# A change to a kernel

A Trainium2 kernel in Tile for eight cores. Each change is traced through the code before it is run; then its result is given, and at the end why.

## The inputs

From the reference program:

~~~python
kernel_name = 'mk_flamingo_gated_d1_seqx_r8_024e00'
~~~

The reference program's inputs, by name, type and shape, before any split over the cores:

~~~text
x: bfloat16 [32, 56, 128]
ctx_1024: bfloat16 [32, 1500, 128]
g_xattn: bfloat16 [1]
g_ffn: bfloat16 [1]
L0_xattn_Wq: bfloat16 [128, 1024]
L0_xattn_Wk: bfloat16 [128, 1024]
L0_xattn_Wv: bfloat16 [128, 1024]
L0_xattn_Wo: bfloat16 [1024, 128]
L0_ffn_gamma1: bfloat16 [128]
L0_ffn_Wq: bfloat16 [128, 128]
L0_ffn_bq: bfloat16 [128]
L0_ffn_Wdown: bfloat16 [128, 64]
L0_ffn_bdown: bfloat16 [64]
L0_ffn_Wup: bfloat16 [64, 256]
L0_ffn_bup: bfloat16 [256]
L0_ffn_Wo: bfloat16 [128, 128]
L0_ffn_bo: bfloat16 [128]
L0_ffn_gamma2: bfloat16 [128]
L0_ffn_Wg: bfloat16 [128, 8]
L0_ffn_bg: bfloat16 [8]
L0_ffn_We: bfloat16 [8, 128, 128]
~~~

## The kernel

This version passes the check below.

~~~python
from concourse import mybir
F32 = mybir.dt.float32
BF = mybir.dt.bfloat16
ACTF = mybir.ActivationFunctionType
ALU = mybir.AluOpType
AX = mybir.AxisListType
def input_shard_spec():
    ax = ("core_a", "core_b", "hbm")
    return {"x": (ax, None, None), "ctx_1024": (ax, None, None)}
def kernel(tc, ins, outs):
    nc = tc.nc
    out = outs[0]
    T = 112
    with (
        tc.sbuf_pool(name="sb", bufs=1) as sb,
        tc.psum_pool(name="ps", bufs=8) as ps,
    ):
        def bank(dt=F32):
            return ps.tile([128, 512 if dt == F32 else 1024], dt, name="bank", tag="bank")
        nc.scalar.preload_act_table_set("natural_log_exp_and_others")
        xs = sb.tile([T, 2, 128], BF, name="xs")
        cx = sb.tile([T, 2, 128], BF, name="cx")
        wq = sb.tile([128, 1024], BF, name="wq")
        wk = sb.tile([128, 1024], BF, name="wk")
        wv = sb.tile([128, 1024], BF, name="wv")
        wo = sb.tile([128, 8, 128], BF, name="wo")
        wdn = sb.tile([128, 64], BF, name="wdn")
        wup = sb.tile([64, 256], BF, name="wup")
        fwq = sb.tile([128, 128], BF, name="fwq")
        fwo = sb.tile([128, 128], BF, name="fwo")
        fwe = sb.tile([128, 8, 128], BF, name="fwe")
        fwg = sb.tile([128, 8], BF, name="fwg")
        gam = sb.tile([128, 2], BF, name="gam")
        bdn = sb.tile([64, 1], BF, name="bdn")
        bq_b = sb.tile([T, 128], BF, name="bq_b")
        bup_b = sb.tile([T, 256], BF, name="bup_b")
        bo_b = sb.tile([T, 128], BF, name="bo_b")
        bg_b = sb.tile([T, 8], BF, name="bg_b")
        gg = sb.tile([T, 2], BF, name="gg")
        nc.sync.dma_start(out=xs[:], in_=ins["x"][:, :, :].flatten().rearrange("(t p d) -> p t d", p=T, d=128))
        for b2 in range(2):
            src = ins["ctx_1024"][:, 0:56, :].rearrange("(t b) s d -> b s t d", b=2)[b2]
            nc.scalar.dma_start(out=cx[b2 * 56:b2 * 56 + 56, :, :], in_=src)
        nc.sync.dma_start(out=wk[:], in_=ins["L0_xattn_Wk"][:, :])
        nc.sync.dma_start(out=wq[:], in_=ins["L0_xattn_Wq"][:, :])
        nc.scalar.dma_start(out=wv[:], in_=ins["L0_xattn_Wv"][:, :])
        nc.sync.dma_start(out=wo[:], in_=ins["L0_xattn_Wo"][:, :].rearrange("(h p) d -> p h d", p=128))
        nc.sync.dma_start(out=wdn[:], in_=ins["L0_ffn_Wdown"][:, :])
        nc.sync.dma_start(out=wup[:], in_=ins["L0_ffn_Wup"][:, :])
        nc.sync.dma_start(out=fwq[:], in_=ins["L0_ffn_Wq"][:, :])
        nc.sync.dma_start(out=fwo[:], in_=ins["L0_ffn_Wo"][:, :])
        nc.sync.dma_start(out=fwe[:], in_=ins["L0_ffn_We"][:, :, :].rearrange("e d f -> d e f"))
        nc.sync.dma_start(out=fwg[:], in_=ins["L0_ffn_Wg"][:, :])
        ident = sb.tile([128, 128], BF, name="ident")
        nc.gpsimd.memset(ident[:], 1.0)
        nc.gpsimd.affine_select(out=ident[:], in_=ident[:], pattern=[[-1, 128]], compare_op=ALU.is_equal,
                                fill=0.0, base=0, channel_multiplier=1)
        ctxT = sb.tile([128, 2, 2, 64], BF, name="ctxT")
        nc.gpsimd.memset(ctxT[:], 0.0)
        mask = sb.tile([128, 8, 64], BF, name="mask")
        nc.gpsimd.memset(mask[:], 0.0)
        for b2 in range(2):
            sl = mask[b2 * 64:b2 * 64 + 64, :, :]
            nc.gpsimd.affine_select(out=sl, in_=sl, pattern=[[0, 8], [-1, 64]], compare_op=ALU.is_ge,
                                    fill=-1.0e9, base=0, channel_multiplier=1)
        blk = sb.tile([128, 2], BF, name="blk")
        nc.gpsimd.memset(blk[:], 0.0)
        nc.gpsimd.memset(blk[0:64, 0:1], 1.0)
        nc.gpsimd.memset(blk[64:128, 1:2], 1.0)
        P = sb.tile([128, 2, 8, 2, 64], BF, name="P")
        nc.gpsimd.memset(P[:, :, :, :, 56:64], 0.0)
        def bcast(dst, name, col=None):
            src = ins[name][:].partition_broadcast(T)
            nc.gpsimd.dma_start(out=dst, in_=src)
        bcast(gg[:, 0:1], "g_xattn")
        nc.gpsimd.dma_start(out=gam[:, 0:1], in_=ins["L0_ffn_gamma1"][:].unsqueeze(1))
        nc.gpsimd.dma_start(out=bdn[:], in_=ins["L0_ffn_bdown"][:].unsqueeze(1))
        bcast(bq_b[:], "L0_ffn_bq")
        bcast(bup_b[:], "L0_ffn_bup")
        bcast(bo_b[:], "L0_ffn_bo")
        nc.gpsimd.dma_start(out=gam[:, 1:2], in_=ins["L0_ffn_gamma2"][:].unsqueeze(1))
        bcast(bg_b[:], "L0_ffn_bg")
        bcast(gg[:, 1:2], "g_ffn")
        def stats(src, name):
            st = sb.tile([T, 6], F32, name="st" + name)
            mv = sb.tile([T, 2], F32, name="mv" + name)
            nc.vector.bn_stats(out=st[:], in_=src)
            nc.vector.bn_aggr(out=mv[:], in_=st[:])
            return mv
        def rsqrt(v, n, name):
            l = sb.tile([T, n], F32, name="ln" + name)
            r = sb.tile([T, n], F32, name="rs" + name)
            nc.scalar.activation(out=l[:], in_=v, func=ACTF.Ln)
            nc.scalar.activation(out=r[:], in_=l[:], func=ACTF.Exp, scale=-0.5)
            return r
        xnT = sb.tile([128, 2, T], BF, name="xnT")
        mv1 = [stats(xs[:, t, :], f"a{t}") for t in range(2)]
        var1 = sb.tile([T, 2], F32, name="var1")
        for t in range(2):
            nc.vector.tensor_scalar(out=var1[:, t:t + 1], in0=mv1[t][:, 1:2], scalar1=1e-5, scalar2=None, op0=ALU.add)
        rs1 = rsqrt(var1[:], 2, "a")
        xn = sb.tile([T, 2, 128], BF, name="xn")
        for t in range(2):
            nc.vector.tensor_scalar(out=xn[:, t, :], in0=xs[:, t, :], scalar1=mv1[t][:, 0:1], scalar2=rs1[:, t:t + 1],
                                    op0=ALU.subtract, op1=ALU.mult)
        cps = bank(BF)
        for t in range(2):
            nc.tensor.transpose(cps[:, t * T:(t + 1) * T], cx[:, t, :], ident[0:T, 0:T])
        nc.vector.tensor_copy(out=ctxT[:, :, :, 0:56], in_=cps[:, 0:224].rearrange("p (t b s) -> p t b s", t=2, b=2))
        xps = bank(BF)
        for t in range(2):
            nc.tensor.transpose(xps[:, t * T:(t + 1) * T], xn[:, t, :], ident[0:T, 0:T])
        nc.vector.tensor_copy(out=xnT[:], in_=xps[:, 0:224].rearrange("p (t s) -> p t s", t=2))
        kT = sb.tile([128, 8, 224], BF, name="kT")
        qT = sb.tile([128, 8, 224], BF, name="qT")
        vsb = sb.tile([128, 4, 512], BF, name="vsb")
        eng = [0]
        def evac(o, i):
            if eng[0] % 2 == 0:
                nc.scalar.copy(out=o, in_=i)
            else:
                nc.vector.tensor_copy(out=o, in_=i)
            eng[0] += 1
        for (w, src, dst) in ((wk, ctxT[:, :, :, 0:56], kT), (wq, xnT[:], qT)):
            for g in range(4):
                pb = bank()
                for j in range(2):
                    hp = 2 * g + j
                    nc.tensor.matmul(pb[:, j * 224:(j + 1) * 224], lhsT=w[:, hp * 128:(hp + 1) * 128], rhs=src,
                                     start=True, stop=True)
                evac(dst[:, 2 * g:2 * g + 2, :], pb[:, 0:448].rearrange("p (j n) -> p j n", j=2))
        sc = {}
        negm = sb.tile([128, 2, 2, 8], BF, name="negm")
        for t in range(2):
            for hh in range(2):
                s = bank()
                sc[t, hh] = s
                nc.tensor.matmul(s[:], lhsT=ident[:], rhs=mask[:], start=True, stop=False, skip_group_check=True)
            for hp in range(8):
                for b2 in range(2):
                    b = 2 * t + b2
                    for hh in range(2):
                        h0 = hh * 64
                        nc.tensor.matmul(
                            sc[t, hh][b2 * 64:b2 * 64 + 56, hp * 64:hp * 64 + 56],
                            lhsT=qT[h0:h0 + 64, hp, b * 56:b * 56 + 56],
                            rhs=kT[h0:h0 + 64, hp, b * 56:b * 56 + 56],
                            start=False, stop=False, skip_group_check=True)
            for hh in range(2):
                sv = sc[t, hh][:].rearrange("p (h k) -> p h k", h=8)
                nc.vector.tensor_reduce(out=negm[:, t, hh, :], in_=sv[:, :, 0:56], axis=AX.X, op=ALU.max, negate=True)
                nc.tensor.matmul(sc[t, hh][:], lhsT=ident[:],
                                 rhs=negm[:, t, hh, :].unsqueeze(2).to_broadcast([128, 8, 64]),
                                 start=False, stop=True, skip_group_check=True)
                nc.scalar.activation(out=P[:, t, :, hh, 0:56], in_=sv[:, :, 0:56], func=ACTF.Exp, scale=0.125)
        wv4 = wv[:].rearrange("p (h j v) -> p h j v", h=8, j=2)
        for b in range(4):
            pb = bank()
            for hh in range(2):
                nc.tensor.matmul(pb[hh * 64:hh * 64 + 64, :], lhsT=ctxT[:, b // 2, b % 2, :], rhs=wv4[:, :, hh, :],
                                 start=True, stop=True)
            evac(vsb[:, b, :], pb[:])
        gamf = sb.tile([128, 2], F32, name="gamf")
        nc.vector.tensor_copy(out=gamf[:], in_=gam[:])
        w3 = sb.tile([128, 384], BF, name="w3")
        b3 = sb.tile([T, 384], F32, name="b3")
        pb = bank(BF)
        nc.tensor.transpose(pb[0:64, 0:128], wdn[:], ident[:])
        wdT = sb.tile([64, 128], BF, name="wdT")
        nc.vector.tensor_copy(out=wdT[:], in_=pb[0:64, 0:128])
        pb = bank()
        nc.tensor.matmul(pb[:, 0:256], lhsT=wdT[:], rhs=wup[:], start=True, stop=True)
        kvv = pb[:, 0:256].rearrange("p (g c d) -> p g c d", g=16, c=2)
        nc.vector.tensor_scalar(out=w3[:, 128:256].rearrange("p (g d) -> p g d", g=16), in0=kvv[:, :, 0, :],
                                scalar1=gamf[:, 0:1], scalar2=None, op0=ALU.mult)
        nc.vector.tensor_scalar(out=w3[:, 256:384].rearrange("p (d g) -> p g d", g=16), in0=kvv[:, :, 1, :],
                                scalar1=gamf[:, 0:1], scalar2=None, op0=ALU.mult)
        nc.vector.tensor_scalar(out=w3[:, 0:128], in0=fwq[:], scalar1=gamf[:, 0:1], scalar2=None, op0=ALU.mult)
        pb = bank()
        nc.tensor.matmul(pb[0:T, 0:256], lhsT=bdn[:].to_broadcast([64, T]), rhs=wup[:], start=True, stop=True)
        bkv = pb[0:T, 0:256].rearrange("p (g c d) -> p g c d", g=16, c=2)
        bup4 = bup_b[:].rearrange("p (g c d) -> p g c d", g=16, c=2)
        nc.vector.tensor_copy(out=b3[:, 0:128], in_=bq_b[:])
        nc.vector.tensor_tensor(out=b3[:, 128:256].rearrange("p (g d) -> p g d", g=16), in0=bkv[:, :, 0, :],
                                in1=bup4[:, :, 0, :], op=ALU.add)
        nc.vector.tensor_tensor(out=b3[:, 256:384].rearrange("p (d g) -> p g d", g=16), in0=bkv[:, :, 1, :],
                                in1=bup4[:, :, 1, :], op=ALU.add)
        weg = sb.tile([128, 1024], BF, name="weg")
        wgg = sb.tile([128, 8], BF, name="wgg")
        nc.vector.tensor_scalar(out=weg[:], in0=fwe[:].rearrange("p e f -> p (e f)"), scalar1=gamf[:, 1:2], scalar2=None, op0=ALU.mult)
        nc.vector.tensor_scalar(out=wgg[:], in0=fwg[:], scalar1=gamf[:, 1:2], scalar2=None, op0=ALU.mult)
        tg = sb.tile([T, 2], F32, name="tg")
        nc.vector.tensor_scalar(out=tg[:], in0=gg[:], scalar1=20.0, scalar2=-20.0, op0=ALU.min, op1=ALU.max)
        nc.scalar.activation(out=tg[:], in_=tg[:], func=ACTF.Exp, scale=2.0)
        nc.vector.tensor_scalar(out=tg[:], in0=tg[:], scalar1=1.0, scalar2=None, op0=ALU.add)
        nc.vector.reciprocal(out=tg[:], in_=tg[:])
        nc.vector.tensor_scalar(out=tg[:], in0=tg[:], scalar1=-2.0, scalar2=1.0, op0=ALU.mult, op1=ALU.add)
        PTs = sb.tile([128, 2, 8, 128], BF, name="PTs")
        rr = sb.tile([128, 2, 16], F32, name="rr")
        on = sb.tile([128, 2, 8, 2, 64], BF, name="on")
        oT = sb.tile([128, 2, 8, T], BF, name="oT")
        x1 = sb.tile([T, 2, 128], F32, name="x1")
        fin = sb.tile([T, 2, 128], BF, name="fin")
        for t in range(2):
            pt = bank(BF)
            for hp in range(8):
                nc.tensor.transpose(pt[:, hp * 128:(hp + 1) * 128], P[:, t, hp, :, :].rearrange("p a b -> p (a b)"), ident[:])
            nc.vector.tensor_copy(out=PTs[:, t, :, :], in_=pt[:].rearrange("p (h n) -> p h n", h=8))
            sm = bank()
            for hp in range(8):
                nc.tensor.matmul(sm[:, hp * 2:hp * 2 + 2], lhsT=PTs[:, t, hp, :], rhs=blk[:], start=True, stop=True)
            nc.vector.reciprocal(out=rr[:, t, :], in_=sm[:, 0:16])
            pv = [bank(), bank()]
            for hp in range(8):
                for b2 in range(2):
                    for hh in range(2):
                        h0 = hh * 64
                        nc.tensor.matmul(
                            pv[hh][b2 * 64:b2 * 64 + 64, hp * 64:hp * 64 + 64],
                            lhsT=PTs[h0:h0 + 56, t, hp, b2 * 64:b2 * 64 + 64],
                            rhs=vsb[h0:h0 + 56, 2 * t + b2, hp * 64:hp * 64 + 64],
                            start=True, stop=True)
            r3 = rr[:, t, :].rearrange("p (h j) -> p h j", j=2)
            for hh in range(2):
                nc.vector.tensor_tensor(out=on[:, t, :, hh, :], in0=pv[hh][:].rearrange("p (h v) -> p h v", h=8),
                                        in1=r3[:, :, hh].unsqueeze(2).to_broadcast([128, 8, 64]), op=ALU.mult)
            ot = bank(BF)
            for hp in range(8):
                nc.tensor.transpose(ot[:, hp * 128:(hp + 1) * 128], on[:, t, hp, :, :].rearrange("p a b -> p (a b)"), ident[:])
            nc.scalar.copy(out=oT[:, t, :, :].rearrange("p h (b s) -> p h b s", b=2),
                           in_=ot[:].rearrange("p (h b s) -> p h b s", h=8, b=2)[:, :, :, 0:56])
            ao = bank()
            for hp in range(8):
                nc.tensor.matmul(ao[0:T, 0:128], lhsT=oT[:, t, hp, :], rhs=wo[:, hp, :], start=(hp == 0), stop=(hp == 7))
            nc.vector.scalar_tensor_tensor(out=x1[:, t, :], in0=ao[0:T, 0:128], scalar=tg[:, 0:1], in1=xs[:, t, :],
                                           op0=ALU.mult, op1=ALU.add)
        for t in range(2):
            mv = stats(x1[:, t, :], f"b{t}")
            v2 = sb.tile([T, 2], F32, name=f"v2{t}")
            xc = sb.tile([T, 128], BF, name=f"xc{t}")
            nc.vector.tensor_scalar(out=xc[:], in0=x1[:, t, :], scalar1=mv[:, 0:1], scalar2=None, op0=ALU.subtract)
            nc.vector.tensor_scalar(out=v2[:, 0:1], in0=mv[:, 1:2], scalar1=1.0 + 1e-6, scalar2=1e-11, op0=ALU.mult, op1=ALU.add)
            nc.vector.tensor_scalar(out=v2[:, 1:2], in0=mv[:, 1:2], scalar1=1e-5, scalar2=None, op0=ALU.add)
            rs = rsqrt(v2[:], 2, f"b{t}")
            h0 = sb.tile([T, 128], F32, name=f"h0{t}")
            h0b = sb.tile([T, 128], F32, name=f"h0b{t}")
            nc.gpsimd.tensor_scalar(out=h0[:], in0=x1[:, t, :], scalar1=mv[:, 0:1], scalar2=None, op0=ALU.subtract)
            nc.gpsimd.tensor_scalar(out=h0[:], in0=h0[:], scalar1=rs[:, 1:2], scalar2=None, op0=ALU.mult)
            nc.gpsimd.tensor_tensor(out=h0b[:], in0=h0[:], in1=bo_b[:], op=ALU.add)
            pb = bank(BF)
            nc.tensor.transpose(pb[:, 0:T], xc[:], ident[0:T, 0:T])
            xcT = sb.tile([128, T], BF, name=f"xcT{t}")
            nc.vector.tensor_copy(out=xcT[:], in_=pb[:, 0:T])
            pq = bank()
            nc.tensor.matmul(pq[0:T, 0:384], lhsT=xcT[:], rhs=w3[:], start=True, stop=True)
            qkv = sb.tile([T, 384], BF, name=f"qkv{t}")
            nc.vector.scalar_tensor_tensor(out=qkv[:, 0:256], in0=pq[0:T, 0:256], scalar=rs[:, 0:1], in1=b3[:, 0:256],
                                           op0=ALU.mult, op1=ALU.add)
            nc.vector.scalar_tensor_tensor(out=qkv[:, 256:384], in0=pq[0:T, 256:384], scalar=rs[:, 0:1], in1=b3[:, 256:384],
                                           op0=ALU.mult, op1=ALU.add)
            pr = sb.tile([T, 16, 16, 8], BF, name=f"pr{t}")
            q4 = qkv[:, 0:128].rearrange("p (h d) -> p h d", h=16).unsqueeze(2).to_broadcast([T, 16, 16, 8])
            k4 = qkv[:, 128:256].rearrange("p (g d) -> p g d", g=16).unsqueeze(1).to_broadcast([T, 16, 16, 8])
            nc.vector.tensor_tensor(out=pr[:], in0=q4, in1=k4, op=ALU.mult)
            at = bank()
            prv = pr[:].rearrange("p h g d -> p (h g) d")
            for d in range(8):
                nc.tensor.matmul(at[0:T, 0:256], lhsT=ident[0:T, 0:T], rhs=prv[:, :, d], start=(d == 0), stop=False,
                                 skip_group_check=True)
            av = at[0:T, 0:256].rearrange("p (h g) -> p h g", h=16)
            nm = sb.tile([T, 16], BF, name=f"nm{t}")
            nc.vector.tensor_reduce(out=nm[:], in_=av, axis=AX.X, op=ALU.max, negate=True)
            nc.tensor.matmul(at[0:T, 0:256], lhsT=ident[0:T, 0:T], rhs=nm[:].unsqueeze(2).to_broadcast([T, 16, 16]),
                             start=False, stop=True, skip_group_check=True)
            p2 = sb.tile([T, 16, 16], BF, name=f"p2{t}")
            nc.scalar.activation(out=p2[:], in_=av, func=ACTF.Exp, scale=float(8.0 ** -0.5))
            p4 = p2[:].unsqueeze(2).to_broadcast([T, 16, 8, 16])
            v4 = qkv[:, 256:384].rearrange("p (d g) -> p d g", d=8).unsqueeze(1).to_broadcast([T, 16, 8, 16])
            pr2 = sb.tile([T, 16, 8, 16], BF, name=f"pr2{t}")
            nc.vector.tensor_tensor(out=pr2[:], in0=p4, in1=v4, op=ALU.mult)
            s2 = sb.tile([T, 16], F32, name=f"s2{t}")
            nc.vector.tensor_reduce(out=s2[:], in_=p2[:], axis=AX.X, op=ALU.add)
            nc.vector.reciprocal(out=s2[:], in_=s2[:])
            ov = bank()
            pr2v = pr2[:].rearrange("p h d g -> p (h d) g")
            for g in range(16):
                nc.tensor.matmul(ov[0:T, 0:128], lhsT=ident[0:T, 0:T], rhs=pr2v[:, :, g], start=(g == 0), stop=(g == 15))
            of = sb.tile([T, 16, 8], BF, name=f"of{t}")
            nc.vector.tensor_tensor(out=of[:], in0=ov[0:T, 0:128].rearrange("p (h d) -> p h d", h=16),
                                    in1=s2[:].unsqueeze(2).to_broadcast([T, 16, 8]), op=ALU.mult)
            pb = bank(BF)
            nc.tensor.transpose(pb[:, 0:T], of[:].rearrange("p h d -> p (h d)"), ident[0:T, 0:T])
            ofT = sb.tile([128, T], BF, name=f"ofT{t}")
            nc.vector.tensor_copy(out=ofT[:], in_=pb[:, 0:T])
            px = bank()
            nc.tensor.matmul(px[0:T, 0:128], lhsT=ofT[:], rhs=fwo[:], start=True, stop=True)
            x2b = sb.tile([T, 128], BF, name=f"x2b{t}")
            x2 = sb.tile([T, 128], F32, name=f"x2{t}")
            nc.vector.tensor_tensor(out=x2b[:], in0=px[0:T, 0:128], in1=h0b[:], op=ALU.add)
            nc.vector.tensor_tensor(out=x2[:], in0=px[0:T, 0:128], in1=h0b[:], op=ALU.add)
            pb = bank(BF)
            nc.tensor.transpose(pb[:, 0:T], x2b[:], ident[0:T, 0:T])
            x2T = sb.tile([128, T], BF, name=f"x2T{t}")
            nc.vector.tensor_copy(out=x2T[:], in_=pb[:, 0:T])
            sq = sb.tile([T, 128], BF, name=f"sq{t}")
            ss = sb.tile([T, 1], F32, name=f"ss{t}")
            nc.scalar.activation(out=sq[:], in_=x2[:], func=ACTF.Square, accum_out=ss[:])
            nc.vector.tensor_scalar(out=ss[:], in0=ss[:], scalar1=1.0 / 128, scalar2=1e-6, op0=ALU.mult, op1=ALU.add)
            r2 = rsqrt(ss[:], 1, f"c{t}")
            rg = sb.tile([T, 1], F32, name=f"rg{t}")
            nc.gpsimd.tensor_tensor(out=rg[:], in0=r2[:], in1=tg[:, 1:2], op=ALU.mult)
            res = sb.tile([T, 128], F32, name=f"res{t}")
            nc.gpsimd.tensor_scalar(out=res[:], in0=x2[:], scalar1=tg[:, 1:2], scalar2=None, op0=ALU.mult)
            nc.gpsimd.tensor_tensor(out=res[:], in0=res[:], in1=x1[:, t, :], op=ALU.add)
            pg = bank()
            nc.tensor.matmul(pg[0:T, 0:8], lhsT=x2T[:], rhs=wgg[:], start=True, stop=True)
            pe = [bank(), bank()]
            for j in range(2):
                nc.tensor.matmul(pe[j][0:T, :], lhsT=x2T[:], rhs=weg[:, j * 512:(j + 1) * 512], start=True, stop=True)
            lg = sb.tile([T, 8], F32, name=f"lg{t}")
            nc.vector.scalar_tensor_tensor(out=lg[:], in0=pg[0:T, 0:8], scalar=r2[:], in1=bg_b[:], op0=ALU.mult, op1=ALU.add)
            gm = sb.tile([T, 1], F32, name=f"gm{t}")
            nc.vector.tensor_reduce(out=gm[:], in_=lg[:], axis=AX.X, op=ALU.max, negate=True)
            ge = sb.tile([T, 8], F32, name=f"ge{t}")
            gs = sb.tile([T, 1], F32, name=f"gs{t}")
            nc.scalar.activation(out=ge[:], in_=lg[:], func=ACTF.Exp, bias=gm[:], accum_out=gs[:])
            nc.vector.reciprocal(out=gs[:], in_=gs[:])
            gw = sb.tile([T, 8], F32, name=f"gw{t}")
            nc.vector.tensor_scalar(out=gw[:], in0=ge[:], scalar1=gs[:], scalar2=rg[:], op0=ALU.mult, op1=ALU.mult)
            em = sb.tile([T, 8, 128], BF, name=f"em{t}")
            nc.vector.tensor_tensor(out=em[:, 0:4, :], in0=pe[0][0:T, :].rearrange("p (e f) -> p e f", e=4),
                                    in1=gw[:, 0:4].unsqueeze(2).to_broadcast([T, 4, 128]), op=ALU.mult)
            for e in range(4, 8):
                nc.scalar.activation(out=em[:, e, :], in_=pe[1][0:T, (e - 4) * 128:(e - 3) * 128], func=ACTF.Copy,
                                     scale=gw[:, e:e + 1])
            pf = bank()
            for e in range(8):
                nc.tensor.matmul(pf[0:T, 0:128], lhsT=ident[0:T, 0:T], rhs=em[:, e, :], start=(e == 0), stop=(e == 7))
            nc.vector.tensor_tensor(out=fin[:, t, :], in0=pf[0:T, 0:128], in1=res[:], op=ALU.add)
        every = sb.tile([T, 8, 2, 128], BF, name="every")
        with tc.collective(replica_groups=[list(range(8))], shared_outs=[every[:]], sems=1) as cc:
            (recv,) = cc.sems
            inc = cc.remote_dma_broadcast_einops(every[:], fin[:], remote_sem=recv, repeat="R p t f -> S p R t f")
            cc.wait_inc(recv, inc, acquire=[every[:]])
        nc.sync.dma_start(out=out[:, :, :].flatten().rearrange("(r t p f) -> p r t f", r=8, t=2, p=T), in_=every[:])
~~~

## The check

Each version is built for the chip and then run in the instruction-level simulator with its race detector on. The run must end, and the outputs must be finite and agree with the reference within bounds. A version can fail by a data race, a semaphore race, a deadlock, NaN or inf, wrong values, a read of memory that it has not written, or a refusal by the build. The simulator fills memory that was never written with NaN and refuses most reads of bytes that still belong to an earlier tile. Tile gives a tile its slot at its first write; tiles of one tag take their slots in the order in which the code first writes them, while other ready work may be reordered; a deadlock over slots is found when the kernel is built. The race detector takes semaphore waits and drains, with what follows from them, as order. Queue order serves between TensorE's matmuls and transposes, except in the row-tile case below; on another engine it does not order a compute instruction's write after an earlier compute instruction's read, whatever the distance. It also counts as data races, when nothing orders them, two engines on one PSUM bank and 32-partition quadrant, reads included; two matmuls from different row tiles of one tiling mode into one bank and quadrant; and two Pool instructions in which different Q7 cores both read or both write the same 16 partitions, the cores being counted from each operand's start partition. A wait on an engine's compute instruction covers its earlier compute instructions. Most reads of SBUF or PSUM bytes last written under another tensor's name are refused, padding included.

## Change 1, to the kernel above

~~~diff
--- before.py
+++ after.py
@@ -37,11 +37,12 @@
         bo_b = sb.tile([T, 128], BF, name="bo_b")
         bg_b = sb.tile([T, 8], BF, name="bg_b")
         gg = sb.tile([T, 2], BF, name="gg")
+        def ctx_src(b2):
+            return ins["ctx_1024"][:, 0:56, :].rearrange("(t b) s d -> b s t d", b=2)[b2]
+        nc.sync.dma_start(out=cx[0:56, :, :], in_=ctx_src(0))
+        nc.scalar.dma_start(out=cx[56:112, :, :], in_=ctx_src(1))
         nc.sync.dma_start(out=xs[:], in_=ins["x"][:, :, :].flatten().rearrange("(t p d) -> p t d", p=T, d=128))
-        for b2 in range(2):
-            src = ins["ctx_1024"][:, 0:56, :].rearrange("(t b) s d -> b s t d", b=2)[b2]
-            nc.scalar.dma_start(out=cx[b2 * 56:b2 * 56 + 56, :, :], in_=src)
-        nc.sync.dma_start(out=wk[:], in_=ins["L0_xattn_Wk"][:, :])
+        nc.scalar.dma_start(out=wk[:], in_=ins["L0_xattn_Wk"][:, :])
         nc.sync.dma_start(out=wq[:], in_=ins["L0_xattn_Wq"][:, :])
         nc.scalar.dma_start(out=wv[:], in_=ins["L0_xattn_Wv"][:, :])
         nc.sync.dma_start(out=wo[:], in_=ins["L0_xattn_Wo"][:, :].rearrange("(h p) d -> p h d", p=128))
@@ -131,7 +132,7 @@
                 evac(dst[:, 2 * g:2 * g + 2, :], pb[:, 0:448].rearrange("p (j n) -> p j n", j=2))
         sc = {}
         negm = sb.tile([128, 2, 2, 8], BF, name="negm")
-        for t in range(2):
+        def scores(t):
             for hh in range(2):
                 s = bank()
                 sc[t, hh] = s
@@ -154,54 +155,51 @@
                                  start=False, stop=True, skip_group_check=True)
                 nc.scalar.activation(out=P[:, t, :, hh, 0:56], in_=sv[:, :, 0:56], func=ACTF.Exp, scale=0.125)
         wv4 = wv[:].rearrange("p (h j v) -> p h j v", h=8, j=2)
-        for b in range(4):
-            pb = bank()
-            for hh in range(2):
-                nc.tensor.matmul(pb[hh * 64:hh * 64 + 64, :], lhsT=ctxT[:, b // 2, b % 2, :], rhs=wv4[:, :, hh, :],
-                                 start=True, stop=True)
-            evac(vsb[:, b, :], pb[:])
-        gamf = sb.tile([128, 2], F32, name="gamf")
-        nc.vector.tensor_copy(out=gamf[:], in_=gam[:])
+        def vproj(t):
+            for b in (2 * t, 2 * t + 1):
+                pb = bank()
+                for hh in range(2):
+                    nc.tensor.matmul(pb[hh * 64:hh * 64 + 64, :], lhsT=ctxT[:, b // 2, b % 2, :], rhs=wv4[:, :, hh, :],
+                                     start=True, stop=True)
+                evac(vsb[:, b, :], pb[:])
         w3 = sb.tile([128, 384], BF, name="w3")
         b3 = sb.tile([T, 384], F32, name="b3")
-        pb = bank(BF)
-        nc.tensor.transpose(pb[0:64, 0:128], wdn[:], ident[:])
-        wdT = sb.tile([64, 128], BF, name="wdT")
-        nc.vector.tensor_copy(out=wdT[:], in_=pb[0:64, 0:128])
-        pb = bank()
-        nc.tensor.matmul(pb[:, 0:256], lhsT=wdT[:], rhs=wup[:], start=True, stop=True)
-        kvv = pb[:, 0:256].rearrange("p (g c d) -> p g c d", g=16, c=2)
-        nc.vector.tensor_scalar(out=w3[:, 128:256].rearrange("p (g d) -> p g d", g=16), in0=kvv[:, :, 0, :],
-                                scalar1=gamf[:, 0:1], scalar2=None, op0=ALU.mult)
-        nc.vector.tensor_scalar(out=w3[:, 256:384].rearrange("p (d g) -> p g d", g=16), in0=kvv[:, :, 1, :],
-                                scalar1=gamf[:, 0:1], scalar2=None, op0=ALU.mult)
-        nc.vector.tensor_scalar(out=w3[:, 0:128], in0=fwq[:], scalar1=gamf[:, 0:1], scalar2=None, op0=ALU.mult)
-        pb = bank()
-        nc.tensor.matmul(pb[0:T, 0:256], lhsT=bdn[:].to_broadcast([64, T]), rhs=wup[:], start=True, stop=True)
-        bkv = pb[0:T, 0:256].rearrange("p (g c d) -> p g c d", g=16, c=2)
-        bup4 = bup_b[:].rearrange("p (g c d) -> p g c d", g=16, c=2)
-        nc.vector.tensor_copy(out=b3[:, 0:128], in_=bq_b[:])
-        nc.vector.tensor_tensor(out=b3[:, 128:256].rearrange("p (g d) -> p g d", g=16), in0=bkv[:, :, 0, :],
-                                in1=bup4[:, :, 0, :], op=ALU.add)
-        nc.vector.tensor_tensor(out=b3[:, 256:384].rearrange("p (d g) -> p g d", g=16), in0=bkv[:, :, 1, :],
-                                in1=bup4[:, :, 1, :], op=ALU.add)
         weg = sb.tile([128, 1024], BF, name="weg")
         wgg = sb.tile([128, 8], BF, name="wgg")
-        nc.vector.tensor_scalar(out=weg[:], in0=fwe[:].rearrange("p e f -> p (e f)"), scalar1=gamf[:, 1:2], scalar2=None, op0=ALU.mult)
-        nc.vector.tensor_scalar(out=wgg[:], in0=fwg[:], scalar1=gamf[:, 1:2], scalar2=None, op0=ALU.mult)
         tg = sb.tile([T, 2], F32, name="tg")
-        nc.vector.tensor_scalar(out=tg[:], in0=gg[:], scalar1=20.0, scalar2=-20.0, op0=ALU.min, op1=ALU.max)
-        nc.scalar.activation(out=tg[:], in_=tg[:], func=ACTF.Exp, scale=2.0)
-        nc.vector.tensor_scalar(out=tg[:], in0=tg[:], scalar1=1.0, scalar2=None, op0=ALU.add)
-        nc.vector.reciprocal(out=tg[:], in_=tg[:])
-        nc.vector.tensor_scalar(out=tg[:], in0=tg[:], scalar1=-2.0, scalar2=1.0, op0=ALU.mult, op1=ALU.add)
+        def prep():
+            gamf = sb.tile([128, 2], F32, name="gamf")
+            nc.vector.tensor_copy(out=gamf[:], in_=gam[:])
+            pb = bank(BF)
+            nc.tensor.transpose(pb[0:64, 0:128], wdn[:], ident[:])
+            wdT = sb.tile([64, 128], BF, name="wdT")
+            nc.vector.tensor_copy(out=wdT[:], in_=pb[0:64, 0:128])
+            pb = bank()
+            nc.tensor.matmul(pb[:, 0:256], lhsT=wdT[:], rhs=wup[:], start=True, stop=True)
+            kvv = pb[:, 0:256].rearrange("p (g c d) -> p g c d", g=16, c=2)
+            nc.vector.tensor_scalar(out=w3[:, 128:256].rearrange("p (g d) -> p g d", g=16), in0=kvv[:, :, 0, :],
+                                    scalar1=gamf[:, 0:1], scalar2=None, op0=ALU.mult)
+            nc.vector.tensor_scalar(out=w3[:, 256:384].rearrange("p (d g) -> p g d", g=16), in0=kvv[:, :, 1, :],
+                                    scalar1=gamf[:, 0:1], scalar2=None, op0=ALU.mult)
+            nc.vector.tensor_scalar(out=w3[:, 0:128], in0=fwq[:], scalar1=gamf[:, 0:1], scalar2=None, op0=ALU.mult)
+            pb = bank()
+            nc.tensor.matmul(pb[0:T, 0:256], lhsT=bdn[:].to_broadcast([64, T]), rhs=wup[:], start=True, stop=True)
+            bkv = pb[0:T, 0:256].rearrange("p (g c d) -> p g c d", g=16, c=2)
+            bup4 = bup_b[:].rearrange("p (g c d) -> p g c d", g=16, c=2)
+            nc.vector.tensor_copy(out=b3[:, 0:128], in_=bq_b[:])
+            nc.vector.tensor_tensor(out=b3[:, 128:256].rearrange("p (g d) -> p g d", g=16), in0=bkv[:, :, 0, :],
+                                    in1=bup4[:, :, 0, :], op=ALU.add)
+            nc.vector.tensor_tensor(out=b3[:, 256:384].rearrange("p (d g) -> p g d", g=16), in0=bkv[:, :, 1, :],
+                                    in1=bup4[:, :, 1, :], op=ALU.add)
+            nc.vector.tensor_scalar(out=weg[:], in0=fwe[:].rearrange("p e f -> p (e f)"), scalar1=gamf[:, 1:2], scalar2=None, op0=ALU.mult)
+            nc.vector.tensor_scalar(out=wgg[:], in0=fwg[:], scalar1=gamf[:, 1:2], scalar2=None, op0=ALU.mult)
         PTs = sb.tile([128, 2, 8, 128], BF, name="PTs")
         rr = sb.tile([128, 2, 16], F32, name="rr")
         on = sb.tile([128, 2, 8, 2, 64], BF, name="on")
         oT = sb.tile([128, 2, 8, T], BF, name="oT")
         x1 = sb.tile([T, 2, 128], F32, name="x1")
         fin = sb.tile([T, 2, 128], BF, name="fin")
-        for t in range(2):
+        def attn_out(t):
             pt = bank(BF)
             for hp in range(8):
                 nc.tensor.transpose(pt[:, hp * 128:(hp + 1) * 128], P[:, t, hp, :, :].rearrange("p a b -> p (a b)"), ident[:])
@@ -210,6 +208,7 @@
             for hp in range(8):
                 nc.tensor.matmul(sm[:, hp * 2:hp * 2 + 2], lhsT=PTs[:, t, hp, :], rhs=blk[:], start=True, stop=True)
             nc.vector.reciprocal(out=rr[:, t, :], in_=sm[:, 0:16])
+            yield
             pv = [bank(), bank()]
             for hp in range(8):
                 for b2 in range(2):
@@ -224,17 +223,20 @@
             for hh in range(2):
                 nc.vector.tensor_tensor(out=on[:, t, :, hh, :], in0=pv[hh][:].rearrange("p (h v) -> p h v", h=8),
                                         in1=r3[:, :, hh].unsqueeze(2).to_broadcast([128, 8, 64]), op=ALU.mult)
+            yield
             ot = bank(BF)
             for hp in range(8):
                 nc.tensor.transpose(ot[:, hp * 128:(hp + 1) * 128], on[:, t, hp, :, :].rearrange("p a b -> p (a b)"), ident[:])
             nc.scalar.copy(out=oT[:, t, :, :].rearrange("p h (b s) -> p h b s", b=2),
                            in_=ot[:].rearrange("p (h b s) -> p h b s", h=8, b=2)[:, :, :, 0:56])
+            yield
             ao = bank()
             for hp in range(8):
                 nc.tensor.matmul(ao[0:T, 0:128], lhsT=oT[:, t, hp, :], rhs=wo[:, hp, :], start=(hp == 0), stop=(hp == 7))
             nc.vector.scalar_tensor_tensor(out=x1[:, t, :], in0=ao[0:T, 0:128], scalar=tg[:, 0:1], in1=xs[:, t, :],
                                            op0=ALU.mult, op1=ALU.add)
-        for t in range(2):
+            yield
+        def ffn(t):
             mv = stats(x1[:, t, :], f"b{t}")
             v2 = sb.tile([T, 2], F32, name=f"v2{t}")
             xc = sb.tile([T, 128], BF, name=f"xc{t}")
@@ -251,6 +253,7 @@
             nc.tensor.transpose(pb[:, 0:T], xc[:], ident[0:T, 0:T])
             xcT = sb.tile([128, T], BF, name=f"xcT{t}")
             nc.vector.tensor_copy(out=xcT[:], in_=pb[:, 0:T])
+            yield
             pq = bank()
             nc.tensor.matmul(pq[0:T, 0:384], lhsT=xcT[:], rhs=w3[:], start=True, stop=True)
             qkv = sb.tile([T, 384], BF, name=f"qkv{t}")
@@ -258,22 +261,26 @@
                                            op0=ALU.mult, op1=ALU.add)
             nc.vector.scalar_tensor_tensor(out=qkv[:, 256:384], in0=pq[0:T, 256:384], scalar=rs[:, 0:1], in1=b3[:, 256:384],
                                            op0=ALU.mult, op1=ALU.add)
+            yield
             pr = sb.tile([T, 16, 16, 8], BF, name=f"pr{t}")
             q4 = qkv[:, 0:128].rearrange("p (h d) -> p h d", h=16).unsqueeze(2).to_broadcast([T, 16, 16, 8])
             k4 = qkv[:, 128:256].rearrange("p (g d) -> p g d", g=16).unsqueeze(1).to_broadcast([T, 16, 16, 8])
             nc.vector.tensor_tensor(out=pr[:], in0=q4, in1=k4, op=ALU.mult)
+            yield
             at = bank()
             prv = pr[:].rearrange("p h g d -> p (h g) d")
             for d in range(8):
                 nc.tensor.matmul(at[0:T, 0:256], lhsT=ident[0:T, 0:T], rhs=prv[:, :, d], start=(d == 0), stop=False,
                                  skip_group_check=True)
             av = at[0:T, 0:256].rearrange("p (h g) -> p h g", h=16)
+            yield
             nm = sb.tile([T, 16], BF, name=f"nm{t}")
             nc.vector.tensor_reduce(out=nm[:], in_=av, axis=AX.X, op=ALU.max, negate=True)
             nc.tensor.matmul(at[0:T, 0:256], lhsT=ident[0:T, 0:T], rhs=nm[:].unsqueeze(2).to_broadcast([T, 16, 16]),
                              start=False, stop=True, skip_group_check=True)
             p2 = sb.tile([T, 16, 16], BF, name=f"p2{t}")
             nc.scalar.activation(out=p2[:], in_=av, func=ACTF.Exp, scale=float(8.0 ** -0.5))
+            yield
             p4 = p2[:].unsqueeze(2).to_broadcast([T, 16, 8, 16])
             v4 = qkv[:, 256:384].rearrange("p (d g) -> p d g", d=8).unsqueeze(1).to_broadcast([T, 16, 8, 16])
             pr2 = sb.tile([T, 16, 8, 16], BF, name=f"pr2{t}")
@@ -281,10 +288,12 @@
             s2 = sb.tile([T, 16], F32, name=f"s2{t}")
             nc.vector.tensor_reduce(out=s2[:], in_=p2[:], axis=AX.X, op=ALU.add)
             nc.vector.reciprocal(out=s2[:], in_=s2[:])
+            yield
             ov = bank()
             pr2v = pr2[:].rearrange("p h d g -> p (h d) g")
             for g in range(16):
                 nc.tensor.matmul(ov[0:T, 0:128], lhsT=ident[0:T, 0:T], rhs=pr2v[:, :, g], start=(g == 0), stop=(g == 15))
+            yield
             of = sb.tile([T, 16, 8], BF, name=f"of{t}")
             nc.vector.tensor_tensor(out=of[:], in0=ov[0:T, 0:128].rearrange("p (h d) -> p h d", h=16),
                                     in1=s2[:].unsqueeze(2).to_broadcast([T, 16, 8]), op=ALU.mult)
@@ -292,6 +301,7 @@
             nc.tensor.transpose(pb[:, 0:T], of[:].rearrange("p h d -> p (h d)"), ident[0:T, 0:T])
             ofT = sb.tile([128, T], BF, name=f"ofT{t}")
             nc.vector.tensor_copy(out=ofT[:], in_=pb[:, 0:T])
+            yield
             px = bank()
             nc.tensor.matmul(px[0:T, 0:128], lhsT=ofT[:], rhs=fwo[:], start=True, stop=True)
             x2b = sb.tile([T, 128], BF, name=f"x2b{t}")
@@ -302,6 +312,7 @@
             nc.tensor.transpose(pb[:, 0:T], x2b[:], ident[0:T, 0:T])
             x2T = sb.tile([128, T], BF, name=f"x2T{t}")
             nc.vector.tensor_copy(out=x2T[:], in_=pb[:, 0:T])
+            yield
             sq = sb.tile([T, 128], BF, name=f"sq{t}")
             ss = sb.tile([T, 1], F32, name=f"ss{t}")
             nc.scalar.activation(out=sq[:], in_=x2[:], func=ACTF.Square, accum_out=ss[:])
@@ -312,11 +323,13 @@
             res = sb.tile([T, 128], F32, name=f"res{t}")
             nc.gpsimd.tensor_scalar(out=res[:], in0=x2[:], scalar1=tg[:, 1:2], scalar2=None, op0=ALU.mult)
             nc.gpsimd.tensor_tensor(out=res[:], in0=res[:], in1=x1[:, t, :], op=ALU.add)
+            yield
             pg = bank()
             nc.tensor.matmul(pg[0:T, 0:8], lhsT=x2T[:], rhs=wgg[:], start=True, stop=True)
             pe = [bank(), bank()]
             for j in range(2):
                 nc.tensor.matmul(pe[j][0:T, :], lhsT=x2T[:], rhs=weg[:, j * 512:(j + 1) * 512], start=True, stop=True)
+            yield
             lg = sb.tile([T, 8], F32, name=f"lg{t}")
             nc.vector.scalar_tensor_tensor(out=lg[:], in0=pg[0:T, 0:8], scalar=r2[:], in1=bg_b[:], op0=ALU.mult, op1=ALU.add)
             gm = sb.tile([T, 1], F32, name=f"gm{t}")
@@ -327,16 +340,42 @@
             nc.vector.reciprocal(out=gs[:], in_=gs[:])
             gw = sb.tile([T, 8], F32, name=f"gw{t}")
             nc.vector.tensor_scalar(out=gw[:], in0=ge[:], scalar1=gs[:], scalar2=rg[:], op0=ALU.mult, op1=ALU.mult)
+            yield
             em = sb.tile([T, 8, 128], BF, name=f"em{t}")
             nc.vector.tensor_tensor(out=em[:, 0:4, :], in0=pe[0][0:T, :].rearrange("p (e f) -> p e f", e=4),
                                     in1=gw[:, 0:4].unsqueeze(2).to_broadcast([T, 4, 128]), op=ALU.mult)
             for e in range(4, 8):
                 nc.scalar.activation(out=em[:, e, :], in_=pe[1][0:T, (e - 4) * 128:(e - 3) * 128], func=ACTF.Copy,
                                      scale=gw[:, e:e + 1])
+            yield
             pf = bank()
             for e in range(8):
                 nc.tensor.matmul(pf[0:T, 0:128], lhsT=ident[0:T, 0:T], rhs=em[:, e, :], start=(e == 0), stop=(e == 7))
             nc.vector.tensor_tensor(out=fin[:, t, :], in0=pf[0:T, 0:128], in1=res[:], op=ALU.add)
+        scores(0)
+        vproj(0)
+        nc.vector.tensor_scalar(out=tg[:], in0=gg[:], scalar1=20.0, scalar2=-20.0, op0=ALU.min, op1=ALU.max)
+        nc.scalar.activation(out=tg[:], in_=tg[:], func=ACTF.Exp, scale=2.0)
+        nc.vector.tensor_scalar(out=tg[:], in0=tg[:], scalar1=1.0, scalar2=None, op0=ALU.add)
+        nc.vector.reciprocal(out=tg[:], in_=tg[:])
+        nc.vector.tensor_scalar(out=tg[:], in0=tg[:], scalar1=-2.0, scalar2=1.0, op0=ALU.mult, op1=ALU.add)
+        scores(1)
+        a0, a1, f0, f1 = attn_out(0), attn_out(1), ffn(0), ffn(1)
+        def run(g, n=1000):
+            for _ in range(n):
+                try:
+                    next(g)
+                except StopIteration:
+                    return
+        run(a0)
+        vproj(1)
+        prep()
+        run(a1, 2)
+        run(f0, 2)
+        run(a1)
+        for _ in range(30):
+            run(f0, 1)
+            run(f1, 1)
         every = sb.tile([T, 8, 2, 128], BF, name="every")
         with tc.collective(replica_groups=[list(range(8))], shared_outs=[every[:]], sems=1) as cc:
             (recv,) = cc.sems
~~~

### Trace

1. Hunks in the diff's order.
   - Loads: `ctx_src(b2)` is added. `cx[0:56]` goes to sync, `cx[56:112]` to scalar, both ahead of `xs`; `wk` moves to scalar.
   - `for t in range(2)` over the score banks becomes `def scores(t)` (`sc`, `negm`, `P`, tag `bank`).
   - The value projection becomes `vproj(t)`, two banks a call, writing `vsb[:, b, :]`.
   - The weight folding becomes `prep()` with `gamf`, `wdT`, `w3`, `b3`, `weg`, `wgg`. The `tg` chain leaves that place.
   - The attention output loop becomes the generator `attn_out(t)` with four yields.
   - The last loop becomes the generator `ffn(t)` with thirteen yields.
   - A driver is added before `every`, holding the call order and `run`.

2. The loads. The removed loop read `...rearrange("(t b) s d -> b s t d", b=2)[b2]` into `cx[b2 * 56:b2 * 56 + 56]`. With b2=0 that is partitions 0 to 55, with b2=1 it is 56 to 111, and the new literals are the same ranges. The two writes are disjoint, and `cps` transposes read `cx[:, t, :]` on 112 partitions, all of them written. `wk` has the same source and destination and only another issuing queue. The Trainium skill's DMA page says all issuers share the same 16 engines and that only the completion semaphore orders a dependent access; Tile draws that wait from the tile access, not from the queue. Both issuers are HWDGE and no cast is involved, so each is legal.

3. Python scoping. `prep` assigns `pb`, `gamf`, `wdT`, `kvv`, `bkv`, `bup4`, all local and all assigned before use. It mutates `w3`, `b3`, `weg`, `wgg` through the closure without rebinding them. `scores` sets `sc[t, hh]`, a dict entry. `attn_out` binds `h0` as an integer and `ffn` binds `h0` as a tile, in separate frames. `gamf` and `wdT` are created once because `prep` is called once. Does any later line still use `gamf` outside `prep`? Its uses for `w3`, `weg` and `wgg` all moved inside, so none is left.

4. Driver by hand. `scores(0)` writes `P[:, 0, ...]`. `vproj(0)` covers b=0 and 1. The `tg` chain runs. `scores(1)` writes `P[:, 1, ...]`. `run(a0)` drives t=0 through all five segments. It reads `P[:, 0]`, `vsb[h0:h0 + 56, 2 * t + b2, ...]` with index 0 or 1, `wo`, `tg[:, 0:1]` and `xs`. Every one has a writer earlier in the code. The columns `P[..., 56:64]` come from the unchanged Pool memset.

5. Next, `vproj(1)` writes b=2 and 3, then `prep()` writes `w3`, `b3`, `weg`, `wgg`. `run(a1, 2)` executes up to the second yield: `pt`, `PTs`, `sm`, `rr`, then `pv` and `on[:, 1]`. The index `2 * t + b2` is 2 or 3, just written. Could `a1` be left short of `x1[:, 1]` when `f1` starts? `run(a1)` with n=1000 carries it through `ot`, `ao`, `x1` to StopIteration, and `f1` is first advanced after that. `run(f0, 2)` in between reads `x1[:, 0, :]`, `w3` and `b3`, all written.

6. Does the driver finish both generators? `ffn` has 13 yields, hence 14 segments. `f0` has done two, so twelve trips finish it; `f1` needs fourteen. The loop gives 30, and an exhausted generator raises StopIteration again, which `run` returns on. The last segment contains `pf` and the write to `fin[:, t, :]`, so both halves of `fin` are written before `cc.remote_dma_broadcast_einops(every[:], fin[:], ...)`.

7. PSUM slots, the serious question: tag `bank` has 8 slots, and a yield can now leave tiles live while the other generator asks for more. Segments of `ffn`, with banks live at the closing yield: 1 (`pb`) 0; 2 (`pq`) 0; 3 none; 4 (`at`) 1; 5 closes `at`, 0; 6 none; 7 (`ov`) 1; 8 reads `ov` and uses a `pb`, 0; 9 (`px`, `pb`) 0; 10 none; 11 (`pg`, two `pe`) 3; 12 reads `pg`, leaving 2; 13 reads both `pe`, 0; 14 (`pf`) 0. Does the stagger stack the threes? `f0` stays two segments ahead. First loop trip: `f0` segment 3, `f1` segment 1. Middle trip: `f0` segment 11 holds 3 while `f1` segment 9 takes two more, 5 in all. Then `f0` 12 with `f1` 10, then `f0` 13 frees its pair before `f1` 11 takes three. The last trips have `f1` alone. The peak in code order is 5.

8. The other stretches: `scores` keeps 2 banks, `vproj` one at a time, and `attn_out` has no bank live over a yield, since `pt` and `sm` are read before the first, both `pv` before the second, `ot` before the third and `ao` before the fourth. So every first write finds its slot released by instructions earlier in the code, and no slot cycle arises. `pg`, `pe[0]`, `pe[1]` are also first written in the order in which they are made.

9. Accumulation across a yield. `at` is opened in segment 4 with `start=(d == 0)` and closed in segment 5 with `start=False, stop=True`. Another generator's matmul with `start=True` may now fall between. The Trainium skill's PSUM page states that such a start clears bits over its own 2 KiB bank and the written quadrants only. `at` is still live, so no other tile has its bank, and its bits stay set. The `ao`, `ov` and `pf` groups open and close inside one segment.

10. Row tiles and bank sharing. In `scores` the K=64 matmuls at `h0` 0 and 64 go to `sc[t, 0]` and `sc[t, 1]`, separate banks. In `attn_out` they go to `pv[0]` and `pv[1]`. `vproj` uses all 128 rows, with the two halves in disjoint quadrants. A reused bank is first written after its reader released it, and that reader had waited on the matmuls. For readers on ACT and DVE, `pe[0]` goes to Vector and `pe[1]` to Scalar, in different banks.

11. Pool. `ffn` issues `tensor_scalar` and `tensor_tensor` on operands that all start at partition 0, for t=0 and t=1 alike, so interleaving keeps core and partition matched. None has a PSUM operand. For `tg`, the Vector and Scalar chain works in place with Tile's dependencies; Pool reads `tg[:, 1:2]` only in segment 10. On Vector, every SBUF pair starts in quadrant 0, so the cross-quadrant hang condition is not met.

12. Values. `evac` alternates on `eng[0]`; eight calls precede `vproj(0)`, so parity goes Scalar, Vector as before, and either engine yields the same copy. No formula changes. SBUF tiles are the same set.

13. Weighing. No fault was found. The riskiest new access is the `at` bank held open across a yield while the other half's matmuls run, closed by `at = bank()` owning its slot until `nc.scalar.activation(out=p2[:], in_=av, ...)`, with a peak of 5 banks out of 8. The forecast is that the version passes.

Verdict before the run: it passes the check (chance of passing: 93 in 100).

### Result

The version passed the check.

## Why change 1 passed

A near version read memory that it had not written, or went out of bounds:

~~~text
concourse.bass_interp.WorkerFailure: Worker process crashed during simulation: 1 (exit code 1), 2 (exit code 1), 3 (exit code 1), 4 (exit code 1), 5 (exit code 1), 6 (exit code 1), 7 (exit code 1), 8 (exit code 1)
Worker 1 raised RuntimeError: Attempt to read data for sbuf tensor tg_228 (id: 47) accessed memory that's uninitialized
(The other workers' errors are in this exception's `raised`, and on stderr.)
~~~

From that version to this one:

~~~diff
--- before.py
+++ after.py
@@ -194,9 +194,4 @@
             nc.vector.tensor_scalar(out=weg[:], in0=fwe[:].rearrange("p e f -> p (e f)"), scalar1=gamf[:, 1:2], scalar2=None, op0=ALU.mult)
             nc.vector.tensor_scalar(out=wgg[:], in0=fwg[:], scalar1=gamf[:, 1:2], scalar2=None, op0=ALU.mult)
-            nc.vector.tensor_scalar(out=tg[:], in0=gg[:], scalar1=20.0, scalar2=-20.0, op0=ALU.min, op1=ALU.max)
-            nc.scalar.activation(out=tg[:], in_=tg[:], func=ACTF.Exp, scale=2.0)
-            nc.vector.tensor_scalar(out=tg[:], in0=tg[:], scalar1=1.0, scalar2=None, op0=ALU.add)
-            nc.vector.reciprocal(out=tg[:], in_=tg[:])
-            nc.vector.tensor_scalar(out=tg[:], in0=tg[:], scalar1=-2.0, scalar2=1.0, op0=ALU.mult, op1=ALU.add)
         PTs = sb.tile([128, 2, 8, 128], BF, name="PTs")
         rr = sb.tile([128, 2, 16], F32, name="rr")
@@ -360,4 +355,9 @@
         scores(0)
         vproj(0)
+        nc.vector.tensor_scalar(out=tg[:], in0=gg[:], scalar1=20.0, scalar2=-20.0, op0=ALU.min, op1=ALU.max)
+        nc.scalar.activation(out=tg[:], in_=tg[:], func=ACTF.Exp, scale=2.0)
+        nc.vector.tensor_scalar(out=tg[:], in0=tg[:], scalar1=1.0, scalar2=None, op0=ALU.add)
+        nc.vector.reciprocal(out=tg[:], in_=tg[:])
+        nc.vector.tensor_scalar(out=tg[:], in0=tg[:], scalar1=-2.0, scalar2=1.0, op0=ALU.mult, op1=ALU.add)
         scores(1)
         a0, a1, f0, f1 = attn_out(0), attn_out(1), ffn(0), ffn(1)
~~~

The place that could most easily break is the read of `tg[:, 0:1]` as the scalar in `attn_out`, in the `scalar_tensor_tensor` that writes `x1[:, t, :]`. The driver calls `run(a0)` before `prep()`, so anything `attn_out(0)` reads must already be written when `run(a0)` emits its instructions. The five lines that fill `tg`, from the clamp of `gg` to the last multiply and add, now stand between `vproj(0)` and `scores(1)`, ahead of `run(a0)`. Tile sees the writer first and orders the read after it.

The near version kept those lines inside `prep()`, after `wgg`. There `run(a0)` emitted the `x1` instruction for t=0 before any write of `tg`, so no dependency on a writer could exist. Its message says the read of `tg_228` met memory that is uninitialized. The message does not name the reader, but the `x1` line in `attn_out(0)` is the only read of `tg` that stands ahead of its writes in that version. The rule comes from the check and the message: a tile must be written earlier in the code than its first read.

What stayed in `prep()` is safe: `w3`, `b3`, `weg` and `wgg` are read only by `ffn`, first advanced by `run(f0, 2)` after `prep()`. In the original kernel straight-line order kept `tg` ahead of the attention output loop.

On a chip. No chip run of this version is shown, and a pass in the simulator leaves that open.

The trace in hindsight. The forecast was right. Step 4 decided it: it walked the driver, placed the `tg` chain before `scores(1)` and `run(a0)`, and listed `tg[:, 0:1]` among reads that have an earlier writer. Step 5 did the same for `w3` and `b3` ahead of `run(f0, 2)`. Recounted, `ffn` has 13 yields and 14 segments, twelve trips finish `f0`, fourteen finish `f1`, and the peak in code order is 4 banks of 8. Step 13 named the `at` bank as riskiest, while the near version broke at `tg`. Step 7 counted one bank too many, and step 13 repeated its 5: in segment 9 both reads of `px` stand before the first write of that segment's `pb`, so `f1` adds one live bank, not two, to the three of `f0`. The conclusion is unchanged, since either count is below 8. The pass settles the doubt over a deadlock on PSUM slots, which is found when the kernel is built, and, for the simulator only, the doubt over `at` held across a yield.

To carry over. When straight-line setup is moved into functions and generators that a driver calls in a new order, list for each call every tile it reads and check that the writer's call stands earlier in the driver, small gate tiles such as `tg` included.
